# A change to a kernel

A Trainium2 kernel in Tile for eight cores. Each change is traced through the code before it is run; then its result is given, and at the end why.

## The inputs

From the reference program:

~~~python
kernel_name = 'mk_flamingo_gated_d1_seqx_r2_8c6eb8'
~~~

The reference program's inputs, by name, type and shape, before any split over the cores:

~~~text
x: bfloat16 [8, 512, 512]
ctx_1024: bfloat16 [8, 77, 512]
g_xattn: bfloat16 [1]
g_ffn: bfloat16 [1]
L0_xattn_Wk: bfloat16 [512, 512]
L0_xattn_Wv: bfloat16 [512, 512]
L0_xattn_bv: bfloat16 [512]
L0_xattn_Wq: bfloat16 [512, 512]
L0_xattn_bq: bfloat16 [512]
L0_xattn_Wo: bfloat16 [512, 512]
L0_xattn_bo: bfloat16 [512]
L0_ffn_w_gate: bfloat16 [1408, 512]
L0_ffn_w_up: bfloat16 [1408, 512]
L0_ffn_w_down: bfloat16 [512, 1408]
~~~

## The kernel

This version passes the check below. Lines that stand in the diff are not repeated here, as marked.

~~~python
from contextlib import ExitStack
from concourse import mybir
from concourse.masks import make_identity
AF = mybir.ActivationFunctionType
ALU = mybir.AluOpType
AX = mybir.AxisListType
# ... lines 7 to 12 stand in the diff
T = 77
# ... lines 14 to 19 stand in the diff
        "ctx_1024": (CORES, None, None),
        "L0_ffn_w_gate": (CORES, None),
# ... lines 22 to 27 stand in the diff
    x, ctx, out = ins["x"], ins["ctx_1024"], outs[0]
    Wk, Wv, Wq, Wo = (ins["L0_xattn_W" + k] for k in "kvqo")
    bv, bq, bo = (ins["L0_xattn_b" + k] for k in "vqo")
    wg, wu, wd = (ins["L0_ffn_w_" + k] for k in ("gate", "up", "down"))
    es = ExitStack()
# ... lines 33 to 104 stand in the diff
                shared_outs=[w[:] for w in wgu] + [wdT[:]] + [e[:] for e in every],
# ... lines 106 to 343 stand in the diff
~~~

## The check

Each version is built for the chip and then run in the instruction-level simulator with its race detector on. The run must end, and the outputs must be finite and agree with the reference within bounds. A version can fail by a data race, a semaphore race, a deadlock, NaN or inf, wrong values, a read of memory that it has not written, or a refusal by the build. The simulator fills memory that was never written with NaN and refuses most reads of bytes that still belong to an earlier tile. Tile gives a tile its slot at its first write; tiles of one tag take their slots in the order in which the code first writes them, while other ready work may be reordered; a deadlock over slots is found when the kernel is built.

## Change 1, to the kernel above

~~~diff
--- before.py
+++ after.py
@@ -7,6 +7,7 @@
 BF = mybir.dt.bfloat16
 F32 = mybir.dt.float32
 I16 = mybir.dt.int16
+ENG = mybir.EngineType
 CORES = ("core_a", "core_b", "hbm")
 D = 512
 I = 1408
@@ -14,6 +15,7 @@
 IR = I // 8
 EPS = 1e-5
 SCALE = float(D) ** -0.5
+WN = (128, 128, 96)
 def input_shard_spec():
     return {
         "x": (CORES, None, None),
@@ -22,6 +24,15 @@
         "L0_ffn_w_up": (CORES, None),
         "L0_ffn_w_down": (CORES, None),
     }
+class Steps:
+    def __init__(self, gen):
+        self.gen = gen
+    def go(self, n=1):
+        for _ in range(n):
+            next(self.gen, None)
+    def rest(self):
+        for _ in self.gen:
+            pass
 def kernel(tc, ins, outs):
     nc = tc.nc
     v, a, g, pe, sp = nc.vector, nc.scalar, nc.gpsimd, nc.tensor, nc.sync
@@ -33,72 +44,27 @@
     with es:
         es.enter_context(nc.allow_low_precision("bf16 intermediates"))
         cst = es.enter_context(tc.sbuf_pool(name="cst", bufs=1))
-        wgu = [cst.tile([128, 8, 4, n], BF, name=f"wgu{j}") for j, n in enumerate((128, 128, 96))]
-        wdT = cst.tile([128, 8, 6, 2, 64], BF, name="wdT")
+        xk = es.enter_context(tc.sbuf_pool(name="xk", bufs=2))
+        psB = es.enter_context(tc.psum_pool(name="psB", bufs=1))
+        wgu = [cst.tile([128, 8, 4, n], BF, name=f"wgu{j}") for j, n in enumerate(WN)]
+        wdT = cst.tile([128, 8, 11, 64], BF, name="wdT")
         every = [cst.tile([128, 8, 512], BF, name=f"every{t}") for t in range(4)]
         mine = [cst.tile([128, 512], BF, name=f"mine{t}") for t in range(4)]
-        gu_s = [cst.tile([128, 4, n], BF, name=f"gu_s{j}") for j, n in enumerate((128, 128, 96))]
-        wd_s = cst.tile([128, 6, 2, 64], BF, name="wd_s")
-        sx = ExitStack()
-        wk = sx.enter_context(tc.sbuf_pool(name="wk", bufs=2))
-        stp = sx.enter_context(tc.sbuf_pool(name="stp", bufs=1))
-        es.callback(sx.close)
-        wraw = stp.tile([128, 3, 512], BF, name="wraw")
-        g.memset(wraw[96:128, 2, :], 0.0)
-        sp.dma_start(out=wraw[:, 0, :], in_=wg[0:128, :])
-        sp.dma_start(out=wraw[0:48, 1, :], in_=wg[128:176, :])
-        sp.dma_start(out=wraw[48:128, 1, :], in_=wu[0:80, :])
-        sp.dma_start(out=wraw[0:96, 2, :], in_=wu[80:176, :])
-        wks = stp.tile([128, 4, 512], BF, name="wks")
-        wqs = stp.tile([128, 4, 512], BF, name="wqs")
-        wvs = stp.tile([128, 4, 512], BF, name="wvs")
-        wos = stp.tile([128, 4, 512], BF, name="wos")
+        gu_s = [cst.tile([128, 4, n], BF, name=f"gu_s{j}") for j, n in enumerate(WN)]
+        wd_s = cst.tile([128, 11, 64], BF, name="wd_s")
         xs = cst.tile([128, 4, 512], BF, name="xs")
-        cs = stp.tile([T, 512], BF, name="cs")
-        draw = stp.tile([128, 704], BF, name="draw")
-        sp.dma_start(out=wks[:], in_=Wk[:, :].rearrange("(c p) d -> p c d", p=128))
-        sp.dma_start(out=cs[:], in_=ctx[0, :, :])
-        sp.dma_start(out=xs[:], in_=x[0, :, :].rearrange("(t p) d -> p t d", p=128))
-        sp.dma_start(out=wqs[:], in_=Wq[:, :].rearrange("(c p) d -> p c d", p=128))
-        sp.dma_start(out=wvs[:], in_=Wv[:, :].rearrange("(c p) d -> p c d", p=128))
-        sp.dma_start(out=wos[:], in_=Wo[:, :].rearrange("(c p) d -> p c d", p=128))
-        sp.dma_start(out=draw[0:64, :], in_=wd[:, 0:704])
-        sp.dma_start(out=draw[64:128, :], in_=wd[:, 704:1408])
-        brow = stp.tile([8, 128], BF, name="brow")
-        g.dma_start(out=brow[0:4, :], in_=bq[:].rearrange("(c p) -> c p", p=128))
-        g.dma_start(out=brow[4:8, :], in_=bv[:].rearrange("(c p) -> c p", p=128))
-        bor = stp.tile([1, 512], BF, name="bor")
-        g.dma_start(out=bor[:], in_=bo[:].unsqueeze(0))
-        gat = cst.tile([128, 2], BF, name="gat")
-        g.dma_start(out=gat[:, 0:1], in_=ins["g_xattn"][:].unsqueeze(0).to_broadcast([128, 1]))
-        g.dma_start(out=gat[:, 1:2], in_=ins["g_ffn"][:].unsqueeze(0).to_broadcast([128, 1]))
+        draw = cst.tile([128, 704], BF, name="draw")
+        dp = cst.tile([128, 704], BF, name="dp")
+        dq = cst.tile([128, 768], BF, name="dq")
         ident = cst.tile([128, 128], BF, name="ident")
-        make_identity(nc, ident[:])
         ones = cst.tile([1, 128], BF, name="ones")
-        g.memset(ones[:], 1.0)
         mhalf = cst.tile([128, 4], F32, name="mhalf")
-        g.memset(mhalf[:], -0.5)
+        gat = cst.tile([1, 2], BF, name="gat")
         tg = cst.tile([128, 2], F32, name="tg")
-        a.activation(tg[:], gat[:], AF.Tanh)
-        def scales(amax, H, NB, pfx):
-            sc = wk.tile([128, H, NB], BF, name=pfx + "sc")
-            inv = wk.tile([128, H, NB], BF, name=pfx + "inv")
-            v.tensor_scalar(sc[:], amax, 1.0 / 6.0, 1e-12, op0=ALU.mult, op1=ALU.max)
-            v.reciprocal(inv[:], sc[:])
-            return sc, inv
-        def round4(src, dst, sc, inv, H, NB, pfx, engines):
-            N = H * 16 * NB
-            vb = lambda ap: ap.rearrange("p (h e b) -> p h e b", h=H, e=16)
-            bc = lambda t: t[:].unsqueeze(2).to_broadcast([128, H, 16, NB])
-            xn = wk.tile([128, N], BF, name=pfx + "xn")
-            mg = wk.tile([128, N], BF, name=pfx + "mg")
-            e0, e1, e2, e3 = engines
-            e0.tensor_tensor(vb(xn[:]), vb(src), bc(inv), op=ALU.mult)
-            v.tensor_scalar(mg[:].bitcast(I16), xn[:].bitcast(I16), 0x7F80, None, op0=ALU.bitwise_and)
-            v.tensor_scalar(mg[:], mg[:], 1.0, 96.0, op0=ALU.max, op1=ALU.mult)
-            e1.tensor_tensor(xn[:], xn[:], mg[:], op=ALU.add)
-            e2.tensor_tensor(xn[:], xn[:], mg[:], op=ALU.subtract)
-            e3.tensor_tensor(vb(dst), vb(xn[:]), bc(sc), op=ALU.mult)
+        Vb = cst.tile([T, 512], BF, name="Vb")
+        pT = [cst.tile([T, 128], BF, name=f"pT{t}") for t in range(4)]
+        x1 = [cst.tile([128, 512], BF, name=f"x1_{t}") for t in range(4)]
+        xqT = [cst.tile([128, 4, 128], BF, name=f"xqT{t}") for t in range(4)]
         cc = es.enter_context(
             tc.collective(
                 replica_groups=[list(range(8))],
@@ -106,238 +72,416 @@
                 sems=8,
             )
         )
-        def bcast(dst, src, sem):
+        def bcast(dst, src, sem, acq):
             inc = cc.remote_dma_broadcast_einops(dst, src, remote_sem=cc.sems[sem], repeat="R p f -> S p R f")
-            return inc
-        with tc.psum_pool(name="ps0", bufs=1) as ps:
-            wp = stp.tile([128, 3, 512], BF, name="wp")
-            wq = stp.tile([128, 3, 512], BF, name="wq")
-            def w_piece(j):
-                n = (128, 128, 96)[j]
-                amax = wk.tile([128, 1, 32], F32, name="wamax")
-                v.tensor_reduce(amax[:], wraw[:, j, :].rearrange("p (h b e) -> p h b e", h=1, e=16), axis=AX.X, op=ALU.max, apply_absolute_value=True)
-                a.copy(wp[:, j, :].rearrange("p (e b) -> p b e", e=16), wraw[:, j, :].rearrange("p (b e) -> p b e", e=16))
-                sc, inv = scales(amax[:], 1, 32, "w")
-                round4(wp[:, j, :], wq[:, j, :], sc, inv, 1, 32, "w", (v, v, g, g))
-                tp = ps.tile([128, 4, 128], BF, name="tr", bufs=4)
-                for c in range(4):
-                    pe.transpose(tp[:, c, 0:n], wq[0:n, j, c * 128:(c + 1) * 128], ident[0:n, 0:n])
-                a.copy(gu_s[j][:], tp[:, :, 0:n])
-            def w_send(j):
-                inc = bcast(wgu[j][:].rearrange("p r c i -> p r (c i)"), gu_s[j][:].rearrange("p c i -> p (c i)"), j)
-                cc.wait_inc(cc.sems[j], inc, acquire=[wgu[j][:]])
-            def tr512(src, dst_evac, rows=128):
-                tp = ps.tile([128, 4, 128], BF, name="tr", bufs=4)
-                for c in range(4):
-                    pe.transpose(tp[:, c, 0:rows], src[:, c * 128:(c + 1) * 128], ident[0:rows, 0:rows])
-                dst_evac(tp)
-            w_piece(0)
-            kT = stp.tile([128, 4, 512], BF, name="kT")
-            for t in range(4):
-                tr512(wks[:, t, :], lambda tp: a.copy(kT[:, :, t * 128:(t + 1) * 128], tp[:]))
-            cT = stp.tile([128, 4, 80], BF, name="cT")
-            tr512(cs[:], lambda tp: v.tensor_copy(cT[:, :, 0:T], tp[:, :, 0:T]), T)
-            w_piece(1)
-            w_send(0)
-            var = stp.tile([128, 4, 2], F32, name="var")
-            rstd = stp.tile([128, 4], F32, name="rstd")
-            nmr = stp.tile([128, 4], F32, name="nmr")
-            for t in range(4):
-                st = wk.tile([128, 6], F32, name="st")
-                v.bn_stats(st[:], xs[:, t, :])
-                v.bn_aggr(var[:, t, :], st[:])
-            v.tensor_scalar(rstd[:], var[:, :, 1], EPS, None, op0=ALU.add)
-            g.tensor_tensor(rstd[:], rstd[:], mhalf[:], op=ALU.pow)
-            v.scalar_tensor_tensor(nmr[:], var[:, :, 0], -1.0, rstd[:], op0=ALU.mult, op1=ALU.mult)
-            kp = ps.tile([128, 4, 80], F32, name="sm", bufs=2)
+            cc.wait_inc(cc.sems[sem], inc, acquire=[acq])
+        es.enter_context(tc.manual_schedule(engines={ENG.PE, ENG.Activation, ENG.DVE, ENG.Pool, ENG.SP}))
+        sx = ExitStack()
+        wk = sx.enter_context(tc.sbuf_pool(name="wk", bufs=3))
+        stp = sx.enter_context(tc.sbuf_pool(name="stp", bufs=1))
+        psA = sx.enter_context(tc.psum_pool(name="psA", bufs=1))
+        es.callback(sx.close)
+        setup = True
+        bor = stp.tile([1, 512], BF, name="bor")
+        brow = stp.tile([8, 128], BF, name="brow")
+        wraw = stp.tile([128, 3, 512], BF, name="wraw")
+        wks, wqs, wvs, wos = (stp.tile([128, 4, 512], BF, name=n) for n in ("wks", "wqs", "wvs", "wos"))
+        cs = stp.tile([T, 512], BF, name="cs")
+        rows = lambda w: w[:, :].rearrange("(c p) d -> p c d", p=128)
+        a.dma_start(out=cs[:], in_=ctx[0, :, :])
+        a.dma_start(out=brow[0:4, :], in_=bq[:].rearrange("(c p) -> c p", p=128))
+        a.dma_start(out=brow[4:8, :], in_=bv[:].rearrange("(c p) -> c p", p=128))
+        a.dma_start(out=gat[:, 0:1], in_=ins["g_xattn"][:].unsqueeze(0))
+        a.dma_start(out=gat[:, 1:2], in_=ins["g_ffn"][:].unsqueeze(0))
+        a.dma_start(out=bor[:], in_=bo[:].unsqueeze(0))
+        sp.dma_start(out=wraw[:, 0, :], in_=wg[0:128, :])
+        sp.dma_start(out=wks[:], in_=rows(Wk))
+        sp.dma_start(out=wraw[0:48, 1, :], in_=wg[128:176, :])
+        sp.dma_start(out=wraw[48:128, 1, :], in_=wu[0:80, :])
+        sp.dma_start(out=wraw[0:96, 2, :], in_=wu[80:176, :])
+        sp.dma_start(out=wqs[:], in_=rows(Wq))
+        sp.dma_start(out=xs[:], in_=x[0, :, :].rearrange("(t p) d -> p t d", p=128))
+        sp.dma_start(out=wvs[:], in_=rows(Wv))
+        sp.dma_start(out=wos[:], in_=rows(Wo))
+        sp.dma_start(out=draw[0:64, :], in_=wd[:, 0:704])
+        sp.dma_start(out=draw[64:128, :], in_=wd[:, 704:1408])
+        make_identity(nc, ident[:])
+        g.memset(wraw[96:128, 2, :], 0.0)
+        g.memset(ones[:], 1.0)
+        g.memset(mhalf[:], -0.5)
+        cavg = stp.tile([128, 128], BF, name="cavg")
+        g.memset(cavg[:], -1.0 / D)
+        def scales(pool, amax, NB, pfx):
+            sc = pool.tile([128, 1, NB], BF, name=pfx + "sc")
+            inv = pool.tile([128, 1, NB], BF, name=pfx + "inv")
+            v.tensor_scalar(sc[:], amax, 1.0 / 6.0, 1e-12, op0=ALU.mult, op1=ALU.max)
+            v.reciprocal(inv[:], sc[:])
+            return sc, inv
+        def round4(pool, src, dst, sc, inv, NB, pfx, e1, e2):
+            N = 16 * NB
+            vb = lambda ap: ap.rearrange("p (e b) -> p e b", e=16)
+            bc = lambda t: t[:].to_broadcast([128, 16, NB])
+            xn = pool.tile([128, N], BF, name=pfx + "xn")
+            mg = pool.tile([128, N], BF, name=pfx + "mg")
+            v.tensor_tensor(vb(xn[:]), vb(src), bc(inv), op=ALU.mult)
+            yield
+            v.tensor_scalar(mg[:].bitcast(I16), xn[:].bitcast(I16), 0x7F80, None, op0=ALU.bitwise_and)
+            v.tensor_scalar(mg[:], mg[:], 1.0, 96.0, op0=ALU.max, op1=ALU.mult)
+            v.tensor_tensor(xn[:], xn[:], mg[:], op=ALU.add)
+            yield
+            e1.tensor_tensor(xn[:], xn[:], mg[:], op=ALU.subtract)
+            yield
+            e2.tensor_tensor(vb(dst), vb(xn[:]), bc(sc), op=ALU.mult)
+            yield
+        turn = [0]
+        def tr_tile():
+            turn[0] += 1
+            if setup and turn[0] % 2:
+                return psA.tile([128, 4, 128], BF, name="trA", bufs=2)
+            return psB.tile([128, 4, 128], BF, name="tr", bufs=2)
+        def tr512(src, evac, rows=128):
+            tp = tr_tile()
+            for c in range(4):
+                pe.transpose(tp[:, c, 0:rows], src[:, c * 128:(c + 1) * 128], ident[0:rows, 0:rows])
+            evac(tp)
+        def mm4(dst, lhsT, rhs):
             for i in range(4):
                 for c in range(4):
-                    pe.matmul(kp[:, i, 0:T], kT[:, c, i * 128:(i + 1) * 128], cT[:, c, 0:T], start=(c == 0), stop=(c == 3))
-            kb = stp.tile([128, 4, 80], BF, name="kb")
-            v.tensor_copy(kb[:, :, 0:T], kp[:, :, 0:T])
-            w_piece(2)
-            w_send(1)
-            bcol = stp.tile([128, 8], BF, name="bcol")
-            tp = ps.tile([128, 8], BF, name="tr", bufs=4)
-            pe.transpose(tp[:], brow[:], ident[0:8, 0:8])
-            v.tensor_copy(bcol[:], tp[:])
-            bvf = stp.tile([128, 4], F32, name="bvf")
-            v.tensor_copy(bvf[:], bcol[:, 4:8])
-            mp = ps.tile([128, 4, 80], F32, name="sm", bufs=2)
-            for i in range(4):
+                    pe.matmul(dst[:, i, 0:T], lhsT[:, c, i * 128:(i + 1) * 128], rhs[:, c, 0:T], start=(c == 0), stop=(c == 3))
+        wp = stp.tile([128, 3, 512], BF, name="wp")
+        wq = stp.tile([128, 3, 512], BF, name="wq")
+        def w_perm(j):
+            a.copy(wp[:, j, :].rearrange("p (e b) -> p b e", e=16), wraw[:, j, :].rearrange("p (b e) -> p b e", e=16))
+        def w_steps(j):
+            amax = wk.tile([128, 1, 32], F32, name="wamax")
+            v.tensor_reduce(amax[:], wraw[:, j, :].rearrange("p (h b e) -> p h b e", h=1, e=16), axis=AX.X, op=ALU.max, apply_absolute_value=True)
+            sc, inv = scales(wk, amax[:], 32, "w")
+            yield
+            yield from round4(wk, wp[:, j, :], wq[:, j, :], sc, inv, 32, "w", g, g)
+        def w_tr(j):
+            n = WN[j]
+            tp = tr_tile()
+            for c in range(4):
+                pe.transpose(tp[:, c, 0:n], wq[0:n, j, c * 128:(c + 1) * 128], ident[0:n, 0:n])
+            return tp
+        def w_send(j):
+            bcast(wgu[j][:].rearrange("p r c i -> p r (c i)"), gu_s[j][:].rearrange("p c i -> p (c i)"), j, wgu[j][:])
+        def d_steps():
+            amax = wk.tile([128, 1, 44], F32, name="damax")
+            v.tensor_reduce(amax[:], draw[:].rearrange("p (h b e) -> p h b e", h=1, e=16), axis=AX.X, op=ALU.max, apply_absolute_value=True)
+            yield
+            sc, inv = scales(wk, amax[:], 44, "d")
+            yield
+            yield from round4(wk, dp[:], dq[:, 0:704], sc, inv, 44, "d", g, g)
+            g.tensor_copy(dq[:, 704:768], dq[:, 0:64])
+        def d_tr():
+            tp, tq = (tr_tile()[:].rearrange("p j (h n) -> p (j h) n", h=2) for _ in range(2))
+            for j in range(5):
+                pe.transpose(tp[:, j, :], dq[0:64, j * 128:(j + 1) * 128], ident[0:64, 0:64])
+            for k in range(5):
+                dst = tp[:, 5 + k, :] if k < 3 else tq[:, k - 3, :]
+                pe.transpose(dst, dq[64:128, 64 + k * 128:192 + k * 128], ident[64:128, 64:128])
+            pe.transpose(tq[:, 2:4, :], dq[:, 640:768], ident[:])
+            for dst, src, r in (
+                (wd_s[:, 0:5, :], tp[:, 0:5, :], slice(0, 128)),
+                (wd_s[:, 6:9, :], tp[:, 5:8, :], slice(0, 128)),
+                (wd_s[:, 9:11, :], tq[:, 0:2, :], slice(0, 128)),
+                (wd_s[0:64, 5, :], tq[0:64, 2, :], slice(0, 64)),
+                (wd_s[64:128, 5, :], tq[64:128, 3, :], slice(64, 128)),
+            ):
+                a.activation(dst, src, AF.Identity, scale=tg[r, 1:2])
+        def d_send():
+            bcast(wdT[:].rearrange("p r j n -> p r (j n)"), wd_s[:].rearrange("p j n -> p (j n)"), 3, wdT[:])
+        kT = stp.tile([128, 4, 512], BF, name="kT")
+        cT = stp.tile([128, 4, 80], BF, name="cT")
+        kb = stp.tile([128, 4, 80], BF, name="kb")
+        Mf = stp.tile([128, 4, 80], F32, name="Mf")
+        Mb = stp.tile([128, 4, 80], BF, name="Mb")
+        Mc = stp.tile([128, 4, 80], BF, name="Mc")
+        bcol = stp.tile([128, 8], BF, name="bcol")
+        bvf = stp.tile([128, 4], F32, name="bvf")
+        bk = stp.tile([128, 80], F32, name="bk")
+        xT = [stp.tile([128, 4, 128], BF, name=f"xT{t}") for t in range(4)]
+        wT = [stp.tile([128, 4, 512], BF, name=f"wT{k}") for k in range(2)]
+        vT = stp.tile([128, 4, 80], BF, name="vT")
+        var = stp.tile([128, 4, 2], F32, name="var")
+        rstd = stp.tile([128, 4], F32, name="rstd")
+        def stat(t):
+            st = wk.tile([128, 6], F32, name="st")
+            v.bn_stats(st[:], xs[:, t, :])
+            v.bn_aggr(var[:, t, :], st[:])
+        def sm_tile():
+            return psA.tile([128, 4, 80], F32, name="sm", bufs=2)
+        def scores(t0, n):
+            p = sm_tile()
+            for t in range(n):
                 for c in range(4):
-                    pe.matmul(mp[:, i, 0:T], wqs[:, c, i * 128:(i + 1) * 128], kb[:, c, 0:T], start=(c == 0), stop=(c == 3))
-            Mb = stp.tile([128, 4, 80], BF, name="Mb")
-            v.tensor_copy(Mb[:, :, 0:T], mp[:, :, 0:T])
-            xT = stp.tile([128, 4, 512], BF, name="xT")
-            for t in range(4):
-                xl = wk.tile([128, 512], BF, name="xl")
-                a.activation(xl[:], xs[:, t, :], AF.Identity, scale=rstd[:, t:t + 1], bias=nmr[:, t:t + 1])
-                tr512(xl[:], lambda tp: a.copy(xT[:, :, t * 128:(t + 1) * 128], tp[:]))
-            scp = ps.tile([128, 4, 80], F32, name="sm", bufs=2)
-            for t in range(4):
-                for c in range(4):
-                    pe.matmul(scp[:, t, 0:T], xT[:, c, t * 128:(t + 1) * 128], Mb[:, c, 0:T], start=(c == 0), stop=False)
-                for c in range(4):
-                    pe.matmul(scp[:, t, 0:T], bcol[:, c:c + 1].to_broadcast([128, 128]), kb[:, c, 0:T], start=False, stop=(c == 3))
-            mx = stp.tile([128, 4], F32, name="mx")
-            v.tensor_reduce(mx[:], scp[:, :, 0:T], axis=AX.X, op=ALU.max)
+                    pe.matmul(p[:, t, 0:T], xT[t0 + t][:, c, :], Mc[:, c, 0:T], start=(c == 0), stop=(c == 3))
+            return p
+        def softmax(p, t0, n):
+            s = wk.tile([128, n, 80], F32, name=f"s{n}")
+            mx = wk.tile([128, n], F32, name=f"mx{n}")
+            sm = wk.tile([128, n], F32, name=f"sm{n}")
+            pb = wk.tile([128, n, 80], BF, name=f"pb{n}")
+            for t in range(n):
+                v.scalar_tensor_tensor(s[:, t, 0:T], p[:, t, 0:T], rstd[:, t0 + t:t0 + t + 1], bk[:, 0:T], op0=ALU.mult, op1=ALU.add)
+            yield
+            v.tensor_reduce(mx[:], s[:, :, 0:T], axis=AX.X, op=ALU.max)
             v.tensor_scalar(mx[:], mx[:], -SCALE, None, op0=ALU.mult)
-            sm = stp.tile([128, 4], F32, name="sm_")
-            pb = stp.tile([128, 4, 80], BF, name="pb")
-            for t in range(4):
-                a.activation(pb[:, t, 0:T], scp[:, t, 0:T], AF.Exp, scale=SCALE, bias=mx[:, t:t + 1], accum_out=sm[:, t:t + 1])
+            yield
+            for t in range(n):
+                a.activation(pb[:, t, 0:T], s[:, t, 0:T], AF.Exp, scale=SCALE, bias=mx[:, t:t + 1], accum_out=sm[:, t:t + 1])
+            yield
             v.reciprocal(sm[:], sm[:])
-            pT = cst.tile([T, 4, 128], BF, name="pT")
-            tp = ps.tile([128, 4, 128], BF, name="tr", bufs=4)
-            for t in range(4):
+            for t in range(n):
                 v.tensor_scalar(pb[:, t, 0:T], pb[:, t, 0:T], sm[:, t:t + 1], None, op0=ALU.mult)
+            yield
+            tp = tr_tile()
+            for t in range(n):
                 pe.transpose(tp[0:T, t, :], pb[:, t, 0:T], ident[:])
-            v.tensor_copy(pT[:], tp[0:T, :, :])
-            w_send(2)
-            wT = [stp.tile([128, 4, 512], BF, name=f"wT{k}") for k in range(2)]
-            for k, w in enumerate((wvs, wos)):
-                for t in range(4):
-                    if t % 2:
-                        tr512(w[:, t, :], lambda tp: v.tensor_copy(wT[k][:, :, t * 128:(t + 1) * 128], tp[:]))
-                    else:
-                        tr512(w[:, t, :], lambda tp: a.copy(wT[k][:, :, t * 128:(t + 1) * 128], tp[:]))
-            vp = ps.tile([128, 4, 80], F32, name="sm", bufs=2)
-            for i in range(4):
-                for c in range(4):
-                    pe.matmul(vp[:, i, 0:T], wT[0][:, c, i * 128:(i + 1) * 128], cT[:, c, 0:T], start=(c == 0), stop=(c == 3))
-            vT = stp.tile([128, 4, 80], BF, name="vT")
-            for i in range(4):
-                v.tensor_scalar(vT[:, i, 0:T], vp[:, i, 0:T], bvf[:, i:i + 1], None, op0=ALU.add)
-            mm = ps.tile([128, 512], F32, name="mm", bufs=2)
-            for c in range(4):
-                pe.matmul(mm[0:T, :], vT[:, c, 0:T], wT[1][:, c, :], start=(c == 0), stop=False)
-            pe.matmul(mm[0:T, :], ones[:, 0:T], bor[:], start=False, stop=True)
-            Vb = cst.tile([T, 512], BF, name="Vb")
-            a.activation(Vb[:], mm[0:T, :], AF.Identity, scale=tg[0:T, 0:1])
-            def d_piece():
-                dp = stp.tile([128, 704], BF, name="dp")
-                dq = stp.tile([128, 704], BF, name="dq")
-                amax = wk.tile([128, 1, 44], F32, name="damax")
-                v.tensor_reduce(amax[:], draw[:].rearrange("p (h b e) -> p h b e", h=1, e=16), axis=AX.X, op=ALU.max, apply_absolute_value=True)
-                a.copy(dp[:].rearrange("p (e b) -> p b e", e=16), draw[:].rearrange("p (b e) -> p b e", e=16))
-                sc, inv = scales(amax[:], 1, 44, "d")
-                round4(dp[:], dq[:], sc, inv, 1, 44, "d", (v, v, g, g))
-                g.memset(wd_s[64:128, 5, :, :], 0.0)
-                for j0, k in ((0, 4), (4, 2)):
-                    tp = ps.tile([128, 4, 128], BF, name="tr", bufs=4)
-                    for j in range(j0, j0 + k):
-                        n = 128 if j < 5 else 64
-                        pe.transpose(tp[0:n, j - j0, :], dq[:, j * 128:j * 128 + n], ident[:])
-                    m = 4 if j0 == 0 else 1
-                    a.activation(wd_s[:, j0:j0 + m, :, :].rearrange("p j h n -> p j (h n)"), tp[:, 0:m, :], AF.Identity, scale=tg[:, 1:2])
-                    if j0:
-                        a.activation(wd_s[0:64, 5, :, :].rearrange("p h n -> p (h n)"), tp[0:64, 1, :], AF.Identity, scale=tg[0:64, 1:2])
-            def d_send():
-                inc = bcast(wdT[:].rearrange("p r j h n -> p r (j h n)"), wd_s[:].rearrange("p j h n -> p (j h n)"), 3)
-                cc.wait_inc(cc.sems[3], inc, acquire=[wdT[:]])
-            x1 = [cst.tile([128, 512], BF, name=f"x1_{t}") for t in range(4)]
-            xqT = [cst.tile([128, 4, 128], BF, name=f"xqT{t}") for t in range(4)]
-            def x_phase(t):
-                m = ps.tile([128, 512], F32, name="mm", bufs=2)
-                pe.matmul(m[:], ident[:], xs[:, t, :], start=True, stop=False)
-                pe.matmul(m[:], pT[:, t, :], Vb[:], start=False, stop=True)
-                st = wk.tile([128, 6], F32, name="st")
-                mv = wk.tile([128, 2], F32, name="mv")
-                v.bn_stats(st[:], m[:])
-                v.bn_aggr(mv[:], st[:])
-                a.copy(x1[t][:], m[:])
-                rb = wk.tile([128, 2], F32, name="rb")
-                g.tensor_scalar(rb[:, 0:1], mv[:, 1:2], EPS, None, op0=ALU.add)
-                g.tensor_tensor(rb[:, 0:1], rb[:, 0:1], mhalf[:, 0:1], op=ALU.pow)
-                v.scalar_tensor_tensor(rb[:, 1:2], mv[:, 0:1], -1.0, rb[:, 0:1], op0=ALU.mult, op1=ALU.mult)
-                xn = wk.tile([128, 512], BF, name="xn2")
-                a.activation(xn[:].rearrange("p (e b) -> p b e", e=16), m[:].rearrange("p (b e) -> p b e", e=16), AF.Identity, scale=rb[:, 0:1], bias=rb[:, 1:2])
-                amax = wk.tile([128, 1, 32], F32, name="xamax")
-                v.tensor_reduce(amax[:], xn[:].rearrange("p (h e b) -> p h b e", h=1, e=16), axis=AX.X, op=ALU.max, apply_absolute_value=True)
-                sc, inv = scales(amax[:], 1, 32, "x")
-                xq = wk.tile([128, 512], BF, name="xq")
-                round4(xn[:], xq[:], sc, inv, 1, 32, "x", (v, v, v, v) if t == 0 else (v, v, g, g))
-                tr512(xq[:], lambda tp: a.copy(xqT[t][:], tp[:]))
-            x_phase(0)
-            d_piece()
-            x_phase(1)
-            d_send()
-            x_phase(2)
-            x_phase(3)
+            yield
+            for t in range(n):
+                a.copy(pT[t0 + t][:], tp[0:T, t, :])
+            yield
+        xm = {}
+        def x_res(t):
+            xm[t] = psB.tile([128, 512], F32, name="mm")
+            pe.matmul(xm[t][:], ident[:], xs[:, t, :], start=True, stop=False)
+        def x_steps(t, e1, e2):
+            m = xm[t]
+            pe.matmul(m[:], pT[t][:], Vb[:], start=False, stop=True)
+            yield
+            st = xk.tile([128, 6], F32, name="xst")
+            mv = xk.tile([128, 2], F32, name="mv")
+            v.bn_stats(st[:], m[:])
+            v.bn_aggr(mv[:], st[:])
+            yield
+            xc = xk.tile([128, 512], BF, name="xc")
+            a.activation(xc[:].rearrange("p (e b) -> p b e", e=16), m[:].rearrange("p (b e) -> p b e", e=16), AF.Identity, scale=-1.0, bias=mv[:, 0:1])
+            a.copy(x1[t][:], m[:])
+            rb = xk.tile([128, 1], F32, name="rb")
+            g.tensor_scalar(rb[:], mv[:, 1:2], 36.0, 36.0 * EPS, op0=ALU.mult, op1=ALU.add)
+            g.tensor_tensor(rb[:], rb[:], mhalf[:, 0:1], op=ALU.pow)
+            yield
+            amax = xk.tile([128, 1, 32], F32, name="xamax")
+            v.tensor_reduce(amax[:], xc[:].rearrange("p (h e b) -> p h b e", h=1, e=16), axis=AX.X, op=ALU.max, apply_absolute_value=True)
+            yield
+            sc = xk.tile([128, 1, 32], BF, name="xsc")
+            inf = xk.tile([128, 1, 32], F32, name="xinf")
+            inv = xk.tile([128, 1, 32], BF, name="xinv")
+            v.tensor_scalar(sc[:], amax[:], rb[:], 1e-12, op0=ALU.mult, op1=ALU.max)
+            v.reciprocal(inf[:], sc[:])
+            v.tensor_scalar(inv[:], inf[:], rb[:], -6.0, op0=ALU.mult, op1=ALU.mult)
+            yield
+            xq = xk.tile([128, 512], BF, name="xq")
+            yield from round4(xk, xc[:], xq[:], sc, inv, 32, "x", e1, e2)
+            tr512(xq[:], lambda tp: a.copy(xqT[t][:], tp[:]))
+            yield
+        w = [Steps(w_steps(j)) for j in range(3)]
+        w[0].go(1)
+        w_perm(0)
+        for t in range(4):
+            tr512(wks[:, t, :], lambda tp: a.copy(kT[:, :, t * 128:(t + 1) * 128], tp[:]))
+        w[0].rest()
+        tr512(cs[:], lambda tp: v.tensor_copy(cT[:, :, 0:T], tp[:, :, 0:T]), T)
+        w_perm(1)
+        w[1].go(2)
+        kp = sm_tile()
+        mm4(kp, kT, cT)
+        w[1].go(2)
+        v.tensor_copy(kb[:, :, 0:T], kp[:, :, 0:T])
+        w_perm(2)
+        tp = w_tr(0)
+        a.copy(gu_s[0][:], tp[:])
+        w_send(0)
+        w[1].rest()
+        tp = tr_tile()
+        pe.transpose(tp[:, 0, 0:8], brow[:], ident[0:8, 0:8])
+        v.tensor_copy(bcol[:], tp[:, 0, 0:8])
+        v.tensor_copy(bvf[:], bcol[:, 4:8])
+        gp_ = sm_tile()
+        pe.matmul(gp_[:, 0, 0:2], ones[:], gat[:], start=True, stop=True)
+        a.activation(tg[:], gp_[:, 0, 0:2], AF.Tanh)
+        mp = sm_tile()
+        mm4(mp, wqs, kb)
+        w[2].go(2)
+        v.tensor_copy(Mb[:, :, 0:T], mp[:, :, 0:T])
+        v.tensor_copy(Mf[:, :, 0:T], mp[:, :, 0:T])
+        for t in range(2):
+            tr512(xs[:, t, :], lambda tp: a.copy(xT[t][:], tp[:]))
+        w[2].go(2)
+        tp = w_tr(1)
+        a.copy(gu_s[1][:], tp[:])
+        w_send(1)
+        w[2].rest()
+        stat(0)
+        g.tensor_scalar(rstd[:, 0:1], var[:, 0, 1:2], EPS, None, op0=ALU.add)
+        g.tensor_tensor(rstd[:, 0:1], rstd[:, 0:1], mhalf[:, 0:1], op=ALU.pow)
+        cm = sm_tile()
+        for c in range(4):
+            pe.matmul(cm[:, 0, 0:T], cavg[:], Mb[:, c, 0:T], start=(c == 0), stop=(c == 3))
+        for c in range(4):
+            pe.matmul(cm[:, 1, 0:T], bcol[:, c:c + 1].to_broadcast([128, 128]), kb[:, c, 0:T], start=(c == 0), stop=(c == 3))
+        v.tensor_tensor(Mc[:, :, 0:T], Mf[:, :, 0:T], cm[:, 0:1, 0:T].to_broadcast([128, 4, T]), op=ALU.add)
+        v.tensor_copy(bk[:, 0:T], cm[:, 1, 0:T])
+        s0 = scores(0, 1)
+        sm0 = Steps(softmax(s0, 0, 1))
+        d = Steps(d_steps())
+        sm0.go(1)
+        sm0.go(2)
+        for t in range(4):
+            ev = (lambda tp: v.tensor_copy(wT[0][:, :, t * 128:(t + 1) * 128], tp[:])) if t % 2 else (lambda tp: a.copy(wT[0][:, :, t * 128:(t + 1) * 128], tp[:]))
+            tr512(wvs[:, t, :], ev)
+        sm0.rest()
+        tp = w_tr(2)
+        a.copy(gu_s[2][:], tp[:, :, 0:96])
+        w_send(2)
+        a.copy(dp[:].rearrange("p (e b) -> p b e", e=16), draw[:].rearrange("p (b e) -> p b e", e=16))
+        for t in range(4):
+            ev = (lambda tp: v.tensor_copy(wT[1][:, :, t * 128:(t + 1) * 128], tp[:])) if t % 2 else (lambda tp: a.copy(wT[1][:, :, t * 128:(t + 1) * 128], tp[:]))
+            tr512(wos[:, t, :], ev)
+        vp = sm_tile()
+        mm4(vp, wT[0], cT)
+        for i in range(4):
+            v.tensor_scalar(vT[:, i, 0:T], vp[:, i, 0:T], bvf[:, i:i + 1], None, op0=ALU.add)
+        x_res(0)
+        mm = psB.tile([128, 512], F32, name="dn")
+        for c in range(4):
+            pe.matmul(mm[0:T, :], vT[:, c, 0:T], wT[1][:, c, :], start=(c == 0), stop=False)
+        pe.matmul(mm[0:T, :], ones[:, 0:T], bor[:], start=False, stop=True)
+        a.activation(Vb[:], mm[0:T, :], AF.Identity, scale=tg[0:T, 0:1])
+        d.go(2)
+        xx = {0: Steps(x_steps(0, v, v))}
+        xx[0].go(3)
+        for t in range(2, 4):
+            tr512(xs[:, t, :], lambda tp: a.copy(xT[t][:], tp[:]))
+        for t in range(1, 4):
+            stat(t)
+        g.tensor_scalar(rstd[:, 1:4], var[:, 1:4, 1], EPS, None, op0=ALU.add)
+        g.tensor_tensor(rstd[:, 1:4], rstd[:, 1:4], mhalf[:, 0:3], op=ALU.pow)
+        xx[0].rest()
+        s1 = scores(1, 3)
+        sm1 = Steps(softmax(s1, 1, 3))
+        sm1.rest()
+        x_res(1)
+        d.rest()
+        xx[1] = Steps(x_steps(1, v, v))
+        xx[1].go(3)
         sx.close()
+        setup = False
         wk = es.enter_context(tc.sbuf_pool(name="wk1", bufs=2, reuse_waits="tile"))
-        ps = es.enter_context(tc.psum_pool(name="ps1", bufs=1, reuse_waits="tile"))
+        psC = es.enter_context(tc.psum_pool(name="psC", bufs=1, reuse_waits="tile"))
         PARTS = (((0, 0, 128, 0), (1, 0, 48, 128)), ((1, 48, 80, 0), (2, 0, 96, 80)))
+        hqs = {}
         def gate_up(t, hh):
             res = []
-            for w, nm in ((0, "g"), (1, "u")):
-                p = ps.tile([128, 2, 512], F32, name=nm)
-                for bk in range(2):
-                    r = hh * 4 + bk * 2
-                    dst = p[:, bk, 0:2 * IR].rearrange("p (r i) -> p r i", r=2)
+            for w_, nm in ((0, "g"), (1, "u")):
+                p = psC.tile([128, 2, 512], F32, name=nm)
+                for bk_ in range(2):
+                    r = hh * 4 + bk_ * 2
+                    dst = p[:, bk_, 0:2 * IR].rearrange("p (r i) -> p r i", r=2)
                     for c in range(4):
-                        for k, (j, o, n, col) in enumerate(PARTS[w]):
+                        for k, (j, o, n, col) in enumerate(PARTS[w_]):
                             pe.matmul(dst[:, :, col:col + n], xqT[t][:, c, :], wgu[j][:, r:r + 2, c, o:o + n], start=(c == 0 and k == 0), stop=(c == 3 and k == 1))
                 res.append(p)
-            return res
-        def h_phase(t):
-            sg = wk.tile([128, I], BF, name="sg")
-            ub_ = wk.tile([128, I], BF, name="ub_")
-            for hh in range(2):
-                gp, up = gate_up(t, hh)
-                pos = lambda tl: tl[:, hh * 704:(hh + 1) * 704].rearrange("p (e k b) -> p k b e", e=16, k=2)
-                nat = lambda p: p[:, :, 0:352].rearrange("p k (b e) -> p k b e", e=16)
-                a.activation(pos(sg), nat(gp), AF.Silu)
-                a.copy(pos(ub_), nat(up))
-            h = wk.tile([128, I], BF, name="h")
-            v.tensor_tensor(h[:], sg[:], ub_[:], op=ALU.mult)
-            ha = wk.tile([128, I], BF, name="ha")
+            gp, up = res
+            sg = wk.tile([128, 704], BF, name="sg", bufs=3)
+            ub = wk.tile([128, 704], BF, name="ub", bufs=3)
+            pos = lambda tl: tl[:].rearrange("p (e k b) -> p k b e", e=16, k=2)
+            nat = lambda p: p[:, :, 0:352].rearrange("p k (b e) -> p k b e", e=16)
+            a.activation(pos(sg), nat(gp), AF.Silu)
+            a.copy(pos(ub), nat(up))
+            h = wk.tile([128, 704], BF, name="h", bufs=3)
+            ha = wk.tile([128, 704], BF, name="ha", bufs=3)
+            return sg, ub, h, ha
+        def h_steps(t, hh, tiles, e1, e2):
+            sg, ub, h, ha = tiles
+            v.tensor_tensor(h[:], sg[:], ub[:], op=ALU.mult)
             a.activation(ha[:], h[:], AF.Abs)
-            m8 = wk.tile([128, 2, 352], BF, name="m8")
-            m4 = wk.tile([128, 2, 176], BF, name="m4")
-            m2 = wk.tile([128, 2, 88], BF, name="m2")
-            m1 = wk.tile([128, 2, 44], BF, name="m1")
-            cur = ha[:].rearrange("p (h n) -> p h n", h=2)
-            for dst, n in ((m8, 352), (m4, 176), (m2, 88), (m1, 44)):
-                v.tensor_tensor(dst[:], cur[:, :, 0:n], cur[:, :, n:2 * n], op=ALU.max)
-                cur = dst[:]
-            sc, inv = scales(m1[:], 2, 44, "h")
-            hq = wk.tile([128, I], BF, name="hq")
-            round4(h[:], hq[:], sc, inv, 2, 44, "h", (v, v, g, g))
-            return hq
-        def down(t, hq):
-            hT = wk.tile([128, 2, 6, 128], BF, name="hT")
-            dn = ps.tile([128, 512], F32, name="dn")
+            yield
+            cur = ha
+            for n in (352, 176, 88, 44):
+                nx = wk.tile([128, n], BF, name=f"m{n}")
+                v.tensor_tensor(nx[:], cur[:, 0:n], cur[:, n:2 * n], op=ALU.max)
+                cur = nx
+            sc, inv = scales(wk, cur[:].unsqueeze(1), 44, "h")
+            yield
+            if t not in hqs:
+                hqs[t] = wk.tile([128, I], BF, name="hq")
+            yield from round4(wk, h[:], hqs[t][:, hh * 704:(hh + 1) * 704], sc, inv, 44, "h", e1, e2)
+        hTs = {}
+        def h_tr(t, hh):
+            if t not in hTs:
+                hTs[t] = wk.tile([128, 11, 128], BF, name="hT")
+            hT, hq = hTs[t], hqs[t]
+            for j0, j1 in ((5, 9), (9, 11)) if hh else ((0, 4), (4, 5)):
+                tp = tr_tile()
+                for j in range(j0, j1):
+                    pe.transpose(tp[:, j - j0, :], hq[:, j * 128:(j + 1) * 128], ident[:])
+                a.copy(hT[:, j0:j1, :], tp[:, 0:j1 - j0, :])
+        def down(t):
+            hT = hTs[t]
+            dn = psB.tile([128, 512], F32, name="dn")
             pe.matmul(dn[:], ident[:], x1[t][:], start=True, stop=False)
-            for hh in range(2):
-                for j0, k in ((0, 4), (4, 2)):
-                    tp = ps.tile([128, 4, 128], BF, name="tr", bufs=2)
-                    for j in range(j0, j0 + k):
-                        n = 128 if j < 5 else 64
-                        c0 = hh * 704 + j * 128
-                        pe.transpose(tp[0:n, j - j0, :], hq[:, c0:c0 + n], ident[:])
-                    if j0 == 0:
-                        a.copy(hT[:, hh, 0:4, :], tp[:])
-                    else:
-                        a.copy(hT[:, hh, 4, :], tp[:, 0, :])
-                        a.copy(hT[0:64, hh, 5, :], tp[0:64, 1, :])
-            for hh in range(2):
-                for j in range(6):
-                    n = 128 if j < 5 else 64
-                    pe.matmul(dn[:], hT[0:n, hh, j, :], wdT[0:n, :, j, hh, :], start=False, stop=(hh == 1 and j == 5))
+            for j in range(11):
+                pe.matmul(dn[:], hT[:, j, :], wdT[:, :, j, :], start=False, stop=(j == 10))
             a.copy(mine[t][:], dn[:])
         def gather(t):
-            inc = bcast(every[t][:], mine[t][:], 4 + t)
-            cc.wait_inc(cc.sems[4 + t], inc, acquire=[every[t][:]])
+            bcast(every[t][:], mine[t][:], 4 + t, every[t][:])
             sp.dma_start(out=out[:, t * 128:(t + 1) * 128, :].rearrange("r p f -> p r f"), in_=every[t][:])
-        hqs = {}
-        for t in range(4):
-            hqs[t] = h_phase(t)
-            if t >= 1:
-                down(t - 1, hqs[t - 1])
-            if t >= 2:
-                gather(t - 2)
+        def hs(t, hh, tiles, e1, e2):
+            return Steps(h_steps(t, hh, tiles, e1, e2))
+        t00 = gate_up(0, 0)
+        d_tr()
+        d_send()
+        xx[1].rest()
+        x_res(2)
+        h = hs(0, 0, t00, v, g)
+        h.rest()
+        t01 = gate_up(0, 1)
+        xx[2] = Steps(x_steps(2, g, g))
+        xx[2].go(4)
+        h = hs(0, 1, t01, v, g)
+        h.go(1)
+        xx[2].go(1)
+        h.rest()
+        t10 = gate_up(1, 0)
+        xx[2].rest()
+        x_res(3)
+        t11 = gate_up(1, 1)
+        h = hs(1, 0, t10, v, g)
+        h.rest()
+        xx[3] = Steps(x_steps(3, g, g))
+        xx[3].go(5)
+        h = hs(1, 1, t11, v, g)
+        h.go(2)
+        h_tr(0, 0)
+        h_tr(0, 1)
+        h.rest()
+        down(0)
+        xx[3].rest()
+        gather(0)
+        t20 = gate_up(2, 0)
+        h = hs(2, 0, t20, v, g)
+        h.rest()
+        t21 = gate_up(2, 1)
+        h_tr(1, 0)
+        h_tr(1, 1)
+        h = hs(2, 1, t21, v, v)
+        h.rest()
+        down(1)
+        gather(1)
+        t30 = gate_up(3, 0)
+        h = hs(3, 0, t30, v, v)
+        h.rest()
+        t31 = gate_up(3, 1)
+        h_tr(2, 0)
+        h_tr(2, 1)
+        h = hs(3, 1, t31, v, v)
+        h.rest()
+        h_tr(3, 0)
+        down(2)
         gather(2)
-        down(3, hqs[3])
+        h_tr(3, 1)
+        down(3)
         gather(3)
~~~

### Trace

1. Hunks in order.
 - Constants `ENG` and `WN`, plus the generator wrapper `Steps`.
 - Buffers: `wdT` becomes [128,8,11,64], `wd_s` [128,11,64], `dq` [128,768] and `gat` [1,2]. New pools are `xk` (2), `psB` (tags tr 2, mm 1, dn 1) and `psA` (trA 2, sm 2). `manual_schedule` covers five engines.
 - `bcast` now also waits. Its semaphores remain 0..2 for weights, 3 for wd and 4+t for outputs.
 - Setup: raw `xs` is transposed, and the layer norm is folded into `Mc`, `bk` and `rstd`. `d_tr` is new.
 - Main part: `psC` (g, u), half-width h tiles, `hT` with 11 chunks, and a hand-written order.

2. PSUM banks. Setup has psB 2+1+1 = 4 and psA 2+2 = 4, so 8. After `sx.close()`, `g` and `u` are [128,2,512] F32, two banks each, so psB 4 + psC 4 = 8. A `tr` tile is 4*128*2 = 1024 bytes, one padded bank. The total equals the eight banks.

3. SBUF. Large `cst` items: wgu 22,528, wdT 11,264, every 32,768, mine 4,096, and about 25 KB of others, near 95 KB. `stp` adds about 45 KB for a while. The sum stays tens of KiB under the roughly 208 KiB usable.

4. Can a slot wait on a reader written later?
 - `sm`: kp, gp_, mp, cm, s0, vp, s1. mp needs kp, whose `kb` copy precedes it. cm needs gp_ (the Tanh precedes), s0 needs mp (the Mb and Mf copies precede), vp needs cm (Mc and bk precede), s1 needs s0 (its reads were in `sm0.go(1)`).
 - `mm`: `x_res(1)` follows `xx[0].rest()`, `x_res(2)` follows `xx[1].rest()`, `x_res(3)` follows `xx[2].rest()`.
 - `sg`, three slots: t11 is fourth and needs t00, multiplied in `h = hs(0, 0, t00, v, g)` and its `rest()`; t20 needs t01, already consumed.
 - `hq`, two slots: hq2 needs `h_tr(0,*)`, earlier. `hT`: hT2 needs `down(0)`, earlier; hT3 needs `down(1)`, earlier.
 Every wait points backwards, so the hand order has no slot cycle.

5. Are generators resumed before their inputs exist? `w[1].go(2)` reads `wp[:,1]` after `w_perm(1)`. `d.rest()` reads `dp` after the ACT copy. `sm0.go(1)` reads `rstd[:,0:1]` and `bk`, both written. `xx[1]` runs across `sx.close()` but uses only `xk`, `cst` and `psB`. `sm1` and `d` are finished before the close. Writers come first throughout.

6. Values of the folded norm. `cavg` is -1/512, so `cm[:,0]` holds minus the column mean of M and `Mc = Mf + cm`. Multiplying by `rstd` then adding `bk` gives the former score. In `x_steps`, `xc` = mean − x and rb = (36var+36eps)^-0.5 = rstd/6, so `sc` = amax·rstd/6. `inv` = (1/sc)·rb·(−6) = −rstd/sc, which flips the sign back. The `Mc` add has one PSUM input. The algebra matches.

7. Values of the 11 chunks. Chunks j=0..4 take half 0, positions 0..639. Chunk 5 takes 640..703 of half 0 from `tq[0:64, 2, :]`, and columns 704..767 of rows 64..127, the copy of columns 0..63, from `tq[64:128, 3, :]`. Chunk 6+k begins at half-1 column 64+128k; the last ends at 704. `hq` uses the same order, e*44+block. Every `wd_s` byte is written before `d_send()`.

8. What does TensorE do inside `d_tr`? After `setup = False`, both tiles come from psB `tr`, so `tp` is one bank and `tq` the other.
 - Trips j=0..4: `pe.transpose(tp[:, j, :], dq[0:64, ...], ident[0:64, 0:64])`. The contraction is 64 rows starting at partition 0, and the output covers 128 partitions, 128 bytes at 128j of `tp`'s bank.
 - Trips k=0..2: source `dq[64:128, ...]` with `ident[64:128, 64:128]`, 64 rows starting at partition 64, into `tp[:, 5 + k, :]`, bytes 640 to 1023 of the same bank.
 - Trips k=3,4 go to `tq[:, 0:2, :]`, then a full 128-row transpose writes `tq[:, 2:4, :]`.

9. Does anything separate trip j=4 from trip k=0? The row tile follows the operand's start partition, here 0 and then 64. The Trainium skill's TensorE page says tiles in different row groups run concurrently, starting about 4 ns apart. Its PSUM page says that different row tiles may not access one bank at the same time, that software must synchronize them, and that writes from different row tiles of one tiling mode into one bank and quadrant raise a collision. Both writes reach all four quadrants of `tp`'s bank. Disjoint columns do not help, since a collision goes by bank and quadrant.

10. Does generated synchronization close it? Two TensorE instructions on one tensor get queue order only, and that is not sufficient across row tiles. Between the two loops there is no wait, no evacuation and no other PE instruction; the first reader is the later `a.activation`. Completion in program order does not stop the two streams from writing in the same cycles. The pair stays unordered.

11. Did the earlier code have such a pair? Its wd transposes took `dq[:, ...]` over 128 rows. Its other partial operands (`ident[0:n, 0:n]`, `ones`, `hT[0:64]`) started at partition 0, so they overlapped their neighbours' rows. In the new code, `brow` (8 rows) and `ones` (1 row) also start at 0. The only operands starting at 64 are those in `d_tr`.

12. The `tq` tail: the full-height transpose shares rows 64..127 with k=3,4 and takes 128 rows to their 64, so the two are not row tiles of one tiling mode.

13. Weighing. Slots, space, values and first writes close. The open fault is `tp` in `d_tr`: row tiles 0 and 64 write one bank back to back, on every schedule, because PE order is fixed. The forecast is a PSUM bank conflict, reported as a race. The remaining doubt is whether the detector treats two instructions of one PE queue as ordered.

Verdict before the run: it fails with a data race (chance of passing: 36 in 100).

### Result

The version failed with a data race.

~~~text
concourse.bass_interp.WorkerRaceCondition: Worker process crashed during simulation: 1 (exit code 1), 3 (exit code 1), 4 (exit code 1), 5 (exit code 1), 6 (exit code 1)
Worker 1 raised bass_rust.PsumBankConflict: PSUM bank conflict (core 0): PE WRITE(tr_647) and the earlier PE WRITE(tr_647) both use PSUM bank 0, partitions 0-31, and nothing orders them: the earlier instruction is PE instruction #416 and engine PE is only synchronized with PE instructions through #338. PSUM collision: two Tensor Engine matmuls from different row tiles (stationary operands at SBUF partitions 0 and 64, tiling mode 64x128) write the same PSUM bank quadrant (partitions 0-127 and 0-127) without ordering. The PE array runs different row tiles of one tiling mode concurrently; on trn2 [cut]
Prior Instruction I-653 :  PE Matmult out=[dt.bfloat16@tr_647_set+256:[[512, 128], [1, 64]]] in=[dt.bfloat16@ident_123_set:[[128, 64], [1, 64]], dt.bfloat16@dq_122_set+512:[[768, 64], [1, 128]]] start_tensor_calc=True stop_tensor_calc=True is_transpose=True tile_size=(64, 128) tile_position=(0, 0) ldweights=False  layer=timed_kernel
Current Instruction I-654 :  PE Matmult out=[dt.bfloat16@tr_647_set+320:[[512, 128], [1, 64]]] in=[dt.bfloat16@ident_123_set+8256:[[128, 64], [1, 64]], dt.bfloat16@dq_122_set+49216:[[768, 64], [1, 128]]] start_tensor_calc=True stop_tensor_calc=True is_transpose=True tile_size=(64, 128) tile_position=(64, 0) ldweights=False  layer=timed_kernel
Prior Instruction Traceback:
File "kernel.py", line 435, in kernel
d_tr()
File "kernel.py", line 180, in d_tr
pe.transpose(tp[:, j, :], dq[0:64, j * 128:(j + 1) * 128], ident[0:64, 0:64])
~~~

## Trying a fix

Steps 9 and 10 found this fault. `tr_647` is `tp` in `d_tr`: I-653 is trip j=4 (+256, row tile 0), I-654 trip k=0 (+320, row tile 64). A repair must give each row tile its own bank, and `tq` already supplies one.

~~~diff
--- before.py
+++ after.py
@@ -180,13 +180,11 @@
                 pe.transpose(tp[:, j, :], dq[0:64, j * 128:(j + 1) * 128], ident[0:64, 0:64])
             for k in range(5):
-                dst = tp[:, 5 + k, :] if k < 3 else tq[:, k - 3, :]
-                pe.transpose(dst, dq[64:128, 64 + k * 128:192 + k * 128], ident[64:128, 64:128])
-            pe.transpose(tq[:, 2:4, :], dq[:, 640:768], ident[:])
+                pe.transpose(tq[:, k, :], dq[64:128, 64 + k * 128:192 + k * 128], ident[64:128, 64:128])
+            pe.transpose(tq[:, 5:7, :], dq[:, 640:768], ident[:])
             for dst, src, r in (
                 (wd_s[:, 0:5, :], tp[:, 0:5, :], slice(0, 128)),
-                (wd_s[:, 6:9, :], tp[:, 5:8, :], slice(0, 128)),
-                (wd_s[:, 9:11, :], tq[:, 0:2, :], slice(0, 128)),
-                (wd_s[0:64, 5, :], tq[0:64, 2, :], slice(0, 64)),
-                (wd_s[64:128, 5, :], tq[64:128, 3, :], slice(64, 128)),
+                (wd_s[:, 6:11, :], tq[:, 0:5, :], slice(0, 128)),
+                (wd_s[0:64, 5, :], tq[0:64, 5, :], slice(0, 64)),
+                (wd_s[64:128, 5, :], tq[64:128, 6, :], slice(64, 128)),
             ):
                 a.activation(dst, src, AF.Identity, scale=tg[r, 1:2])
~~~

Row tile 0 now writes only `tp` and row tile 64 only `tq`, two live tiles in two banks. `tq` uses seven of its eight 64-column pieces, so no space is added, and every byte of `wd_s` is still written from the same chunk. The full-height transpose follows row tile 64 in one bank, as it did before. What remains is a later fault that this stop hid, such as an ordering or value error in the main part. Chance of passing: 80 in 100.

The patched version passed the check.

The pass confirms that the two row tiles no longer meet in one bank and that no further fault stopped this check; the patched version was not run on a chip. The patch cures the fault: the row-64 transposes move to `tq`, with no wait, tile or bank added, and the whole of change 1 stays. No other printed place pairs row tiles 0 and 64 in one tile. One sentence of the try is too strict: a repair need not give each row tile its own bank, because full-height transposes, as in the original kernel, avoid the pair too.

## Why change 1 failed

The rule is the PSUM page's in the Trainium skill: different row tiles must not write one bank quadrant at the same time, and software has to order them. PE queue order does not supply that. The original kernel transposed `dq[:, ...]` over all 128 rows, which protected these lines.

A run on a chip would be at risk: that page records error 1004 or silently wrong sums. This kernel on a chip: not run.

The trace in hindsight. The forecast was right, for the right cause. Steps 8 to 10 decided it.

Two statements elsewhere are false. Step 1: "`bcast` now also waits"; `cc.wait_inc` only declares the count, executes nothing by default, and makes this core's later accesses to the acquired buffer wait. Step 3: "`stp` adds about 45 KB"; its printed tiles come to 49,424 bytes before padding, which leaves the conclusion standing.

The result settles the doubt in step 13: the detector does not treat two instructions of one PE queue as ordered when they write one PSUM bank quadrant from different row tiles of one tiling mode. The patched version passed, so no slot, space or value fault that this check can see lay behind the collision.

To carry over. When a change puts transposes or matmuls on row tiles that share no rows, as with start partitions 0 and 64 here, check that the outputs of two row tiles that nothing orders never share a PSUM bank quadrant. Separate PSUM tiles are one way to ensure this; disjoint columns of one tile and PE queue order do not.
